# A change to a kernel

A Trainium2 kernel in raw Bass. Each change is traced through the code before it is run; then its result is given, and at the end why.

## The inputs

From the reference program:

~~~python
kernel_name = 'mk_hybrid_d1_jaxref_r4_3046f2'
~~~

The reference program's inputs, by name, type and shape:

~~~text
L0_attn_a_x: float32 [2, 1024, 512]
L0_attn_a_norm_scale: float32 [512]
L0_attn_a_conv_w: float32 [512, 1, 4]
L0_attn_a_conv_b: float32 [512]
L0_attn_a_in_proj_w: float32 [1536, 512]
L0_attn_a_dt_bias: float32 [512]
L0_attn_a_head_mix: float32 [16, 16]
L0_attn_a_out_proj_w: float32 [512, 512]
L0_attn_b_w_qkvz: float32 [6144, 512]
L0_attn_b_w_ba: float32 [32, 512]
L0_attn_b_conv_w: float32 [4096, 4]
L0_attn_b_dt_bias: float32 [16]
L0_attn_b_A_log: float32 [16]
L0_attn_b_norm_weight: float32 [128]
L0_attn_b_w_out: float32 [512, 2048]
L0_ffn_w_gate: float32 [512, 2048]
L0_ffn_w_up: float32 [512, 2048]
L0_ffn_w_down: float32 [2048, 512]
~~~

## The kernel

This version passes the check below. Parts that the changes do not touch are left out, as marked.

~~~python
from contextlib import ExitStack, contextmanager
import concourse.bass as bass
from concourse import mybir
P = 128
LN_EPS = 1e-5
F32 = mybir.dt.float32
U8 = mybir.dt.uint8
F32R = mybir.dt.float32r
BF16 = mybir.dt.bfloat16
ALU = mybir.AluOpType
ACT = mybir.ActivationFunctionType
AX = mybir.AxisListType
@contextmanager
def cleared_semaphores(nc, prefix):
    taken = []
    def sem(name):
        taken.append(nc.alloc_semaphore(f"{prefix}_{name}"))
        return taken[-1]
# ... lines 19 to 40 stand in the diff
    import numpy as np
    r, c = np.arange(P)[:, None], np.arange(P)[None, :]
    joins = [((r // (2 * n) == c // (2 * n)) & ((c // n) % 2 == 1) & ((r // n) % 2 == 0)).astype(np.float32)
             for n in (1, 2, 4, 8, 16, 32, 64)]
    return {"ident": np.eye(P, dtype=np.float32), "upto": (r <= c).astype(np.float32),
            "after": (r > c).astype(np.float32),
            "joins": np.ascontiguousarray(np.stack(joins, 1))}
def decay_mixer(nc, psum, consts, x_in, x_out, w):
    BATCH, N, D = x_in.shape
    KD = D // P
# ... lines 51 to 103 stand in the diff
        s_conv = sem("s_conv")
        s_tap = sem("s_tap")
        s_xc = sem("s_xc")
        s_pdt, s_pv, s_pg, s_pp = sem("s_pdt"), sem("s_pv"), sem("s_pg"), sem("s_pp")
        s_arg = sem("s_arg")
        s_ex = sem("s_ex")
        s_dt = sem("s_dt")
# ... lines 111 to 117 stand in the diff
        s_cd = sem("s_cd")
        s_cexp = sem("s_cexp")
        s_car = sem("s_car")
        s_fin = sem("s_fin")
        s_sig = sem("s_sig")
        s_pm = sem("s_pm")
        s_gm = sem("s_gm")
# ... lines 125 to 382 stand in the diff
    HID = w_gate.shape[1]
    KD = D // P
    TT = 512
    SUB = TT // P
    TILES = ROWS // TT
    R = 4
    BLK = HID // (P * R)
    HALVES = 2
    HB = BLK // HALVES
    STEPS = HALVES * TILES
    W = P * R
    with ExitStack() as ctx:
        def sb(n, shape, dt=F32):
            return ctx.enter_context(nc.sbuf_tensor(f"{name}_{n}", shape, dt))
        sem = ctx.enter_context(cleared_semaphores(nc, name))
        part = nc.dram_tensor(f"{name}_part", (ROWS, D), F32, kind="Internal").ap()
        ident = sb("ident", [P, P])
        mhalf = sb("mhalf", [P, SUB])
# ... lines 401 to 408 left out
        stats = sb("stats", [P, SUB, 6])
        mean2, mean, gap, gap2, var, var_eps = (
            sb(n, [P, SUB]) for n in ("mean2", "mean", "gap", "gap2", "var", "var_eps"))
        rstd = sb("rstd", [P, SUB])
        silu = sb("silu", [P, 2, TT])
# ... lines 414 to 424 left out
        s_x = sem("s_x")
        s_res = sem("s_res")
        s_var = sem("s_var")
        s_half = sem("s_half")
        s_rstd = sem("s_rstd")
        s_ln = sem("s_ln")
        s_xn = sem("s_xn")
        s_tr = sem("s_tr")
        s_xhi = sem("s_xhi")
        s_xlo = sem("s_xlo")
        s_gate = sem("s_gate")
# ... lines 436 to 447 left out
        GATE, UP, DOWN = range(3)
# ... lines 449 to 460 left out
        block = ctx.enter_context(nc.Block())
        @block.sync
        def _(sp):
            def load_piece(q):
                j, kind = pieces[q]
                if q >= 2:
                    sp.wait_ge(s_hi, q - 1)
                    sp.wait_ge(s_lo, q - 1)
                if kind == DOWN:
                    src = w_down.rearrange("(b g r) n -> b g (r n)", g=P, r=R)[j]
                    dst = stage[:, q % 2, :]
                else:
                    src = (w_gate, w_up)[kind].rearrange("(k p) n -> p k n", p=P)[:, :, j * W:(j + 1) * W]
                    dst = stage[:, q % 2, :].rearrange("p (k n) -> p k n", n=W)
                sp.dma_start(dst, src).then_inc(s_piece[q % 2], 16)
            def load_next(t):
                sp.wait_ge(s_xn, SUB * (t + 1))
                sp.dma_start(x_tok[:, :, :], tiles(x_in)[(t + 1) % TILES]).then_inc(s_x, 16)
            def load_sum(t):
                sp.dma_start(x_res[:, :, :], tiles(x_in if t < TILES else part)[t % TILES]).then_inc(s_res, 16)
            def store_sum(t):
                sp.wait_ge(s_sum, SUB * (t + 1))
                sp.dma_start(tiles(part if t < TILES else x_out)[t % TILES], x_res[:, :, :]).then_inc(s_store, 16)
                sp.wait_ge(s_store, 16 * (t + 1))
            def tiles(ap):
                return ap.rearrange("(t s p) d -> t p s d", p=P, s=SUB)
            sp.dma_start(ident[:, :], consts["ident"]).then_inc(s_const, 16)
            sp.dma_start(x_tok[:, :, :], tiles(x_in)[0]).then_inc(s_x, 16)
# ... lines 489 to 504 left out
        def _(pool):
            pool.memset(mhalf[:, :], -0.5).then_inc(s_half, 1)
            pool.wait_ge(s_half, 1)
            def rstd_of(t):
                pool.wait_ge(s_var, t + 1)
                pool.tensor_tensor(rstd[:, :], var[:, :], mhalf[:, :], ALU.pow).then_inc(s_rstd, 1)
            def low_part(q):
                raw, hi, lo = piece(q)
                pool.wait_ge(s_hi, q + 1)
                pool.tensor_tensor(lo, raw, hi, ALU.subtract).then_inc(s_lo, 1)
# ... lines 515 to 526 left out
        def _(act):
            def high_part(q):
                raw, hi, _ = piece(q)
# ... lines 530 to 534 left out
            def to_xT(t):
                for k in range(KD):
                    act.wait_ge(s_tr, KD * t + k + 1)
                    bank = (gate_ps if k < 2 else up_ps)[:, k % 2, :]
# ... lines 539 to 582 left out
        def _(dve):
            LN = SUB + 6
# ... lines 585 to 661 left out
            def transposes(t):
                for i in range(SUB):
                    pe.wait_ge(s_xn, SUB * t + i + 1)
                for k in range(KD):
                    bank = (gate_ps if k < 2 else up_ps)[:, k % 2, :]
                    for i in range(SUB):
                        mm = pe.transpose(bank[:, i * P:(i + 1) * P], xn[:, i, k * P:(k + 1) * P], ident[:, :])
                    mm.then_inc(s_tr, 1)
# ... lines 670 to 730 left out
def delta_mixer(nc, psum, consts, x_in, x_out, w):
    ROWS, D = x_in.shape
    BATCH = 2
    KD = D // P
    SUBS = ROWS // P
    CHUNKS = SUBS // BATCH
    KH = 8
    VH = 16
    PAIRS = CHUNKS // 2
    U = 4
    TAPS = 4
# ... lines 742 to 747 left out
    GROUPS = 4
# ... lines 749 to 751 left out
    with ExitStack() as ctx:
        def sb(n, shape, dt=F32):
            return ctx.enter_context(nc.sbuf_tensor(f"b_{n}", shape, dt))
        sem = ctx.enter_context(cleared_semaphores(nc, "b"))
        ident = sb("ident", [P, P])
        upto = sb("upto", [P, P])
        after = sb("after", [P, P])
# ... lines 759 to 761 left out
        full = sb("full", [P, P])
        joins = sb("joins", [P, len(LEVELS), P])
        new_part = sb("new_part", [P, LV, U * P // 2], U8)
        mhalf = sb("mhalf", [P, U])
# ... lines 766 to 777 left out
        stats = sb("stats", [P, SUBS, 6])
        mean2, mean, gap, gap2, var, var_eps, rstd, mhalf16 = (
            sb(n, [P, SUBS]) for n in ("mean2", "mean", "gap", "gap2", "var", "var_eps", "rstd", "mhalf16"))
        raw = sb("raw", [P, 4, BATCH, HALO + P])
        bank = [t[:, lo:lo + U * P].rearrange("p (u t) -> p u t", t=P) for t in psum for lo in (0, U * P)]
# ... lines 783 to 824 left out
        s_x = [sem(f"x{g}") for g in range(GROUPS)]
        block = ctx.enter_context(nc.Block())
# ... lines 827 to 832 left out
            for tile, src in ((ident, "ident"), (upto, "upto"), (after, "after"),
                              (joins, "joins"), (rows, "rows"), (norm_w, "norm_w"), (w_ba, "w_ba"),
                              (taps_all, "taps")):
# ... lines 836 to 862 left out
            pool.tensor_tensor(rstd[:, :], var[:, :], mhalf16[:, :], ALU.pow).then_inc(s["rstd"], 1)
# ... lines 864 to 866 left out
                pool.sem_inc(s["gate"], 1)
# ... lines 868 to 903 left out
                pool.sem_inc(s["gate"], 1)
# ... lines 905 to 1035 left out
            def project(f, m, n):
                copy_qk_or_v(0, n)
                copy_qk_or_v(1, n)
                first_taps(f, m, n)
                copy_z(f, m, n)
# ... lines 1041 to 1122 left out
            dve.tensor_tensor(var[:, :], var_eps[:, :], gap2[:, :], ALU.add).then_inc(s["var"], 1)
# ... lines 1124 to 1166 left out
            def convolve(f, n, tap):
                for i in range(4):
                    if tap == 1:
                        dve.wait_ge(s["tap"], 4 * n + i + 1)
                    else:
                        dve.wait_ge(s["conv"], 12 * n + 4 * (tap - 2) + i + 1)
                    dve.scalar_tensor_tensor(f.conv[:, i, :, :], raw[:, i, :, tap:tap + P],
                                             taps[:, i, tap:tap + 1], f.conv[:, i, :, :],
                                             ALU.mult, ALU.add).then_inc(s["conv"], 1)
# ... lines 1176 to 1242 left out
                    dve.tensor_copy(f.Tt[0:HP, :, HP:P], f.right[0:HP, :, HP:P]).then_inc(f.s["T"], 1)
# ... lines 1244 to 1268 left out
            def gated(f, m):
                dve.wait_ge(f.s["pod"], m + 1)
                dve.wait_ge(f.s["qss"], U * (m + 1))
                dve.tensor_tensor(f.o[:, :, :], f.right[:, :, :], f.qs[:, :, :], ALU.add).then_inc(f.s["o"], 1)
                dve.wait_ge(f.s["o"], m + 1)
                dve.wait_ge(f.s["zact"], m + 1)
                dve.wait_ge(f.s["pd"], m + 1)
                dve.tensor_tensor(f.xf[:, :, :], f.o[:, :, :], f.z_act[:, :, :], ALU.mult).then_inc(f.s["xf"], 1)
# ... lines 1277 to 1281 left out
            def normalised(f, m):
                dve.wait_ge(f.s["rn"], m + 1)
                dve.tensor_tensor(u4(f.rnq[:, :]), u4(f.rn[:, :]), b4(f.rqs[:, 0:2]), ALU.mult).then_inc(f.s["rnq"], 1)
                dve.wait_ge(f.s["rnq"], m + 1)
                dve.wait_ge(f.s["pd"], m + 1)
                dve.tensor_tensor(f.xn[:, :, :], f.xf[:, :, :],
                                  f.rnq[:, :].rearrange("p (u t) -> p u t", t=1).to_broadcast([P, U, P]), ALU.mult
                                  ).then_inc(f.s["xn"], 1)
            def add_up(f, m, c):
                for b in range(BATCH):
                    dve.wait_ge(f.s["po"], 2 * m + b + 1)
                    dst = acc[:, bass.ds(c + b * CHUNKS, 1), :].rearrange("p c d -> p (c d)")
                    dve.tensor_tensor(dst, dst, flat(f.left if b == 0 else f.right), ALU.add
                                      ).then_inc(f.s["acc"], 1)
# ... lines 1296 to 1373 left out
        def _(pe):
# ... lines 1375 to 1425 left out
            def tokens(f, m):
# ... lines 1427 to 1509 left out
            def project_out(f, m):
                pe.wait_ge(f.s["xnT"], m + 1)
# ... lines 1512 to 1626 left out
def layer_stack(nc, ins, out):
# ... lines 1628 to 1630 left out
    with ExitStack() as ctx:
        psum = [ctx.enter_context(nc.psum_tensor(f"banks_{i}", (P, 1024), F32)) for i in range(4)]
        decay_mixer(nc, psum, ins, ins["x"], x1, ins)
        ffn = (ins["ffn_gate"], ins["ffn_up"], ins["ffn_down"])
        feed_forward(nc, psum, "f1", ins, x1, x2, *ffn)
        delta_mixer(nc, psum, ins, x2, x3, ins)
        feed_forward(nc, psum, "f2", ins, x3, out.rearrange("b n d -> (b n) d"), *ffn)
def _laid_out(i):
    import numpy as np
    heads_a, key_heads = 16, 8
# ... lines 1641 to 1647 stand in the diff
    per_head = [taps[:keys].reshape(key_heads, 1, P, -1), taps[keys:2 * keys].reshape(key_heads, 1, P, -1),
                taps[2 * keys:].reshape(key_heads, 2, P, -1)]
    rows = np.stack([i["L0_attn_b_dt_bias"], i["L0_attn_b_A_log"]])
# ... lines 1651 to 1660 stand in the diff
        "w_ba": ba.transpose(1, 0, 2, 3).reshape(-1, width).T.reshape(tiles, P, -1).transpose(1, 0, 2),
        "b_qkvz": i["L0_attn_b_w_qkvz"].T,
        "b_out": i["L0_attn_b_w_out"].T,
        "taps": np.concatenate(per_head, 1).transpose(2, 0, 1, 3),
    }
def kernel(**inputs):
    import numpy as np
    import concourse.bacc as bacc
    from concourse.bass_utils import run_bass_kernel_spmd
# ... lines 1670 to 1674 left out
    shape = inputs["L0_attn_a_x"].shape
# ... lines 1676 to 1679 left out
~~~

## The check

Each version is built for the chip and then run in the instruction-level simulator with its race detector on. The run must end, and the outputs must be finite and agree with the reference within bounds. A version can fail by a data race, a semaphore race, a deadlock, NaN or inf, wrong values, a read of memory that it has not written, or a refusal by the build. The simulator fills memory that was never written with NaN and refuses most reads of bytes that still belong to an earlier tile.

## Change 1, to the kernel above

~~~diff
--- before.py
+++ after.py
@@ -19,22 +19,28 @@
     yield sem
     nc.clear_and_free_semaphores(taken)
     nc.all_engine_barrier()
+def layer_a_order():
+    import numpy as np
+    heads, head, tiles = 16, 32, 4
+    part = head // (2 * tiles)
+    j, h, half, i = np.meshgrid(np.arange(tiles), np.arange(heads), np.arange(2), np.arange(part), indexing="ij")
+    return (h * head + half * (head // 2) + j * part + i).reshape(-1)
 def layer_a_tables():
     import numpy as np
-    tokens, head = 1024, 32
+    tokens, head, tiles, group = 1024, 32, 4, 8
     inv = (1.0 / 10000.0 ** (np.arange(0, head, 2, dtype=np.float32) / np.float32(head))).astype(np.float32)
     angle = np.arange(tokens, dtype=np.float32)[None, :] * inv[:, None]
-    row = np.arange(P) % (head // 2)
+    row = np.arange(tiles)[None, :] * (group // 2) + (np.arange(P) % (group // 2))[:, None]
     rot = np.zeros((P, P), np.float32)
     for m in range(P):
-        h, e = divmod(m, head)
-        if e < head // 2:
-            rot[h * head + e + head // 2, m] = -1.0
+        h, e = divmod(m, group)
+        if e < group // 2:
+            rot[h * group + e + group // 2, m] = -1.0
         else:
-            rot[h * head + e - head // 2, m] = 1.0
+            rot[h * group + e - group // 2, m] = 1.0
     within = np.ones((P, tokens), np.float32)
     within[:, ::64] = 0.0
-    eye = (np.arange(P)[:, None] % head == np.arange(head)[None, :]).astype(np.float32)
+    eye = (np.arange(P)[:, None] % group == np.arange(group)[None, :]).astype(np.float32)
     return {"ident": np.eye(P, dtype=np.float32), "rot": rot, "cos": np.cos(angle)[row], "sin": np.sin(angle)[row],
             "within": within, "eye_head": eye}
 def layer_b_tables():
@@ -51,53 +57,61 @@
     SUB = N // P
     HALF = N // 2
     TAPS = 4
+    CONV = TAPS - 1
     CH = 64
     NCH = N // CH
+    RMS_EPS = 1e-6
+    LN = SUB + 6
+    EARLY = 6
     with ExitStack() as ctx:
         def sb(n, shape, dt=F32):
             return ctx.enter_context(nc.sbuf_tensor(f"a_{n}", shape, dt))
         sem = ctx.enter_context(cleared_semaphores(nc, "a"))
         ident = sb("ident", [P, P])
         rot = sb("rot", [P, P])
-        cos, sin = sb("cos", [P, N]), sb("sin", [P, N])
+        cos, sin = sb("cos", [P, KD, N]), sb("sin", [P, KD, N])
         within = sb("within", [P, N])
         ones = sb("ones", [P, NCH])
-        mhalf = sb("mhalf", [P, SUB])
+        mhalf = sb("mhalf", [P, 2, SUB])
         w_in = sb("w_in", [P, KD, 3 * D])
         w_out = sb("w_out", [P, KD, D])
-        mix = sb("mix", [P, KD, D])
-        mix_rows = sb("mix_rows", [P, KD, D // 32])
-        eye_head = sb("eye_head", [P, 32])
+        mix = sb("mix", [P, P])
+        mix_rows = sb("mix_rows", [P, 16])
+        eye_head = sb("eye_head", [P, P // 16])
         cols = sb("cols", [P, 3 + TAPS, KD])
         x = sb("x", [P, SUB, D])
         y = sb("y", [P, SUB, D])
         stats = sb("stats", [P, SUB, 6])
-        mean2, mean, gap, gap2, var, var_eps, rstd, msq, msq_eps, rrms = (
-            sb(n, [P, SUB]) for n in ("mean2", "mean", "gap", "gap2", "var", "var_eps", "rstd", "msq", "msq_eps",
-                                      "rrms"))
-        xnT = sb("xnT", [P, KD, TAPS - 1 + N])
+        mean2, gap, gap2, var_sum, var_mean, var = (
+            sb(n, [P, SUB]) for n in ("mean2", "gap", "gap2", "var_sum", "var_mean", "var"))
+        mean, grown, shift = (sb(n, [P, BATCH, SUB]) for n in ("mean", "grown", "shift"))
+        floor = sb("floor", [P, 2, SUB])
+        rs = sb("rs", [P, BATCH, 2, SUB])
+        xnT = sb("xnT", [P, KD, CONV + N])
         xc = sb("xc", [P, KD, N])
         gate = sb("gate", [P, KD, N])
-        final = sb("final", [P, KD, N])
-        arg, ex, dt, dec, decs, grow, fade, fade0, v, va, vb = (
-            sb(n, [P, N]) for n in ("arg", "ex", "dt", "dec", "decs", "grow", "fade", "fade0", "v", "va", "vb"))
+        final = sb("final", [P, 2, N])
+        arg, ex, dt, dec, decs, grow, fade, v, va, vb = (
+            sb(n, [P, N]) for n in ("arg", "ex", "dt", "dec", "decs", "grow", "fade", "v", "va", "vb"))
         cd, cdc, ncd, up, down, seeds, csum, carry = (
             sb(n, [P, NCH]) for n in ("cd", "cdc", "ncd", "up", "down", "seeds", "csum", "carry"))
         ps_dt, ps_v, ps_g, ps_p = banks = psum
+        halves = [slice(0, HALF), slice(HALF, N)]
+        s_first = sem("s_first")
         s_tab = sem("s_tab")
         s_w = sem("s_w")
+        s_cs = [sem(f"s_cs{j}") for j in range(KD)]
+        s_wo = sem("s_wo")
         s_set = sem("s_set")
         s_mix = sem("s_mix")
-        s_x = sem("s_x")
+        s_x = [sem(f"s_x{i}") for i in range(2)]
+        s_xr = sem("s_xr")
         s_ln = sem("s_ln")
         s_var = sem("s_var")
-        s_rstd = sem("s_rstd")
-        s_y = sem("s_y")
-        s_sq = sem("s_sq")
-        s_msq = sem("s_msq")
-        s_rrms = sem("s_rrms")
-        s_xy = sem("s_xy")
+        s_rs = sem("s_rs")
+        s_side = sem("s_side")
         s_yn = sem("s_yn")
+        s_xs = sem("s_xs")
         s_tr = sem("s_tr")
         s_sc = sem("s_sc")
         s_clip = sem("s_clip")
@@ -111,7 +125,6 @@
         s_dec = sem("s_dec")
         s_exps = sem("s_exps")
         s_v = sem("s_v")
-        s_gate = sem("s_gate")
         s_va = sem("s_va")
         s_vb = sem("s_vb")
         s_cum = sem("s_cum")
@@ -125,258 +138,355 @@
         s_po = sem("s_po")
         s_res = sem("s_res")
         s_store = sem("s_store")
-        LN = SUB + 6
-        CONV = TAPS - 1
+        def out_bank(i):
+            tile = (ps_dt, ps_g, ps_p, ps_v)[i // 2]
+            return tile[:, (i % 2) * HALF:(i % 2 + 1) * HALF]
         block = ctx.enter_context(nc.Block())
         @block.sync
         def _(sp):
             xr = x_in.rearrange("b (s p) d -> b p s d", p=P)
             outr = x_out.rearrange("(b s p) d -> b p s d", p=P, b=BATCH)
-            for s in range(2):
-                part = slice(s * SUB // 2, (s + 1) * SUB // 2)
-                sp.dma_start(x[:, part, :], xr[0, :, part, :]).then_inc(s_x, 16)
-            for tile, src in ((ident, "ident"), (cols, "cols"), (within, "within"), (rot, "rot"),
-                              (cos, "cos"), (sin, "sin"), (mix_rows, "mix_rows"), (eye_head, "eye_head")):
-                full = tile[:, :] if len(tile.shape) == 2 else tile[:, :, :]
-                sp.dma_start(full, w[src] if src in w else consts[src]).then_inc(s_tab, 16)
-            sp.dma_start(w_in[:, :, :], w["a_in"].rearrange("(k p) n -> p k n", p=P)).then_inc(s_w, 16)
-            sp.dma_start(w_out[:, :, :], w["a_out"].rearrange("(k p) n -> p k n", p=P)).then_inc(s_w, 16)
+            parts = [slice(0, SUB // 2), slice(SUB // 2, SUB)]
+            def load_y(b):
+                for part, done in zip(parts, s_x):
+                    sp.dma_start(y[:, part, :], xr[b, :, part, :]).then_inc(done, 16)
+            load_y(0)
+            for tile, src in ((ident, "ident"), (cols, "cols")):
+                sp.dma_start(tile[:], w[src] if src in w else consts[src]).then_inc(s_first, 16)
+            for k in range(KD):
+                sp.dma_start(w_in[:, k, :], w["a_in"][k * P:(k + 1) * P, :]).then_inc(s_w, 16)
+            for tile, src in ((rot, "rot"), (within, "within"), (mix_rows, "mix_rows"), (eye_head, "eye_head")):
+                sp.dma_start(tile[:], w[src] if src in w else consts[src]).then_inc(s_tab, 16)
+            for j in range(KD):
+                sp.dma_start(cos[:, j, :], consts["cos"][:, j, :]).then_inc(s_cs[j], 16)
+                sp.dma_start(sin[:, j, :], consts["sin"][:, j, :]).then_inc(s_cs[j], 16)
+                if j == 0:
+                    sp.wait_ge(s_tr, KD)
+                    load_y(1)
+                    sp.dma_start(x[:, :, :], xr[0]).then_inc(s_xr, 16)
+            sp.dma_start(w_out[:, :, :], w["a_out"].rearrange("(k p) n -> p k n", p=P)).then_inc(s_wo, 16)
             for b in range(BATCH):
-                for s in range(2):
-                    part = slice(s * SUB // 2, (s + 1) * SUB // 2)
-                    sp.wait_ge(s_res, SUB * b + (s + 1) * SUB // 2)
+                for part in parts:
+                    sp.wait_ge(s_res, SUB * b + part.stop)
                     sp.dma_start(outr[b][:, part, :], x[:, part, :]).then_inc(s_store, 16)
                 if b < BATCH - 1:
                     sp.wait_ge(s_store, 32 * (b + 1))
-                    for s in range(2):
-                        part = slice(s * SUB // 2, (s + 1) * SUB // 2)
-                        sp.dma_start(x[:, part, :], xr[b + 1, :, part, :]).then_inc(s_x, 16)
+                    sp.dma_start(x[:, :, :], xr[b + 1]).then_inc(s_xr, 16)
             sp.wait_ge(s_store, 32 * BATCH)
         @block.gpsimd
         def _(pool):
-            pool.memset(mhalf[:, :], -0.5).then_inc(s_set, 1)
+            pool.memset(mhalf[:, :, :], -0.5).then_inc(s_set, 1)
             pool.memset(ones[:, :], 1.0).then_inc(s_set, 1)
             pool.memset(carry[:, 0:1], 0.0).then_inc(s_set, 1)
-            pool.memset(xnT[:, :, 0:TAPS - 1], 0.0).then_inc(s_set, 1)
+            pool.memset(xnT[:, :, 0:CONV], 0.0).then_inc(s_set, 1)
             pool.wait_ge(s_set, 4)
-            pool.wait_ge(s_tab, 16 * 8)
-            with pool.Fori(0, BATCH) as b:
-                pool.wait_ge(s_var, b + 1)
-                pool.tensor_tensor(rstd[:, :], var[:, :], mhalf[:, :], ALU.pow).then_inc(s_rstd, 1)
-                pool.wait_ge(s_msq, b + 1)
-                pool.tensor_tensor(rrms[:, :], msq_eps[:, :], mhalf[:, :], ALU.pow).then_inc(s_rrms, 1)
+            def rsqrt_of_variance(b):
+                pool.wait_ge(s_var, 2 * (b + 1))
+                pool.tensor_tensor(rs[:, b, :, :], floor[:, :, :], mhalf[:, :, :], ALU.pow).then_inc(s_rs, 1)
+            rsqrt_of_variance(0)
+            for n in range(BATCH * KD):
+                if n == 0:
+                    rsqrt_of_variance(1)
+                j = n % KD
+                if n < KD:
+                    pool.wait_ge(s_cs[j], 32)
+                pool.wait_ge(s_v, n + 1)
+                pool.wait_ge(s_cum, 3 * n)
+                pool.tensor_tensor(va[:, :], v[:, :], cos[:, j, :], ALU.mult).then_inc(s_va, 1)
+                pool.wait_ge(s_dt, n + 1)
+                pool.wait_ge(s_vb, 2 * n + 2)
+                pool.tensor_tensor(va[:, :], vb[:, :], dt[:, :], ALU.mult).then_inc(s_va, 1)
+        @block.scalar
+        def _(act):
+            def scaled(b, k):
+                act.wait_ge(s_tr, KD * b + k + 1)
+                if b > 0:
+                    act.wait_ge(s_conv, CONV * (KD * (b - 1) + k + 1))
+                act.activation(xnT[:, k, CONV:], (ps_p if b > 0 else banks[k])[:, :], ACT.Copy,
+                               scale=cols[:, 0, k:k + 1]).then_inc(s_sc, 1)
+            def first_tap(b, k):
+                n = b * KD + k
+                act.wait_ge(s_clip, n + 1)
+                act.wait_ge(s_pg, KD * b)
+                act.activation(xc[:, k, :], xnT[:, k, 0:N], ACT.Copy, scale=cols[:, 3, k:k + 1]).then_inc(s_tap, 1)
+            def silu(b, k):
+                n = b * KD + k
+                act.wait_ge(s_conv, CONV * (n + 1))
+                act.activation(xc[:, k, :], xc[:, k, :], ACT.Silu, bias=cols[:, 1, k:k + 1]).then_inc(s_xc, 1)
+            act.wait_ge(s_first, 32)
+            act.wait_ge(s_set, 4)
+            for k in range(KD):
+                scaled(0, k)
+            for k in range(KD):
+                first_tap(0, k)
+            for b in range(BATCH):
+                for k in range(KD):
+                    silu(b, k)
                 for j in range(KD):
                     n = b * KD + j
-                    pool.wait_ge(s_v, n + 1)
-                    pool.wait_ge(s_cum, 3 * n)
-                    pool.tensor_tensor(va[:, :], v[:, :], cos[:, :], ALU.mult).then_inc(s_va, 1)
-                    pool.wait_ge(s_dt, n + 1)
-                    pool.wait_ge(s_vb, 2 * n + 2)
-                    pool.tensor_tensor(va[:, :], vb[:, :], dt[:, :], ALU.mult).then_inc(s_va, 1)
-        @block.scalar
-        def _(act):
-            act.wait_ge(s_tab, 16 * 8)
-            with act.Fori(0, BATCH) as b:
-                for i in range(SUB):
-                    act.wait_ge(s_y, SUB * b + i + 1)
-                    act.wait_ge(s_sq, SUB * b + i)
-                    act.activation(final[:, 0, 0:D], y[:, i, :], ACT.Square,
-                                   accum_out=msq[:, i:i + 1]).then_inc(s_sq, 1)
-                for k in range(KD):
-                    act.wait_ge(s_tr, KD * b + k + 1)
-                    act.activation(xnT[:, k, TAPS - 1:], banks[k][:, :], ACT.Copy,
-                                   scale=cols[:, 0, k:k + 1]).then_inc(s_sc, 1)
-                for k in range(KD):
-                    n = b * KD + k
-                    act.wait_ge(s_clip, n + 1)
-                    act.activation(xc[:, k, :], xnT[:, k, 0:N], ACT.Copy, scale=cols[:, 3, k:k + 1]).then_inc(s_tap, 1)
-                for k in range(KD):
-                    n = b * KD + k
-                    act.wait_ge(s_conv, CONV * (n + 1))
-                    act.activation(xc[:, k, :], xc[:, k, :], ACT.Silu, bias=cols[:, 1, k:k + 1]).then_inc(s_xc, 1)
-                for j in range(KD):
-                    n = b * KD + j
+                    early = {1: (0, 1), 2: (2, 3)}.get(j, ()) if b < BATCH - 1 else ()
                     act.wait_ge(s_arg, n + 1)
                     act.activation(ex[:, :], arg[:, :], ACT.Exp).then_inc(s_ex, 1)
                     act.wait_ge(s_ex, 2 * n + 1)
                     act.activation(ex[:, :], ex[:, :], ACT.Ln, bias=1.0).then_inc(s_ex, 1)
+                    if early:
+                        scaled(b + 1, early[0])
                     act.wait_ge(s_pv, n + 1)
                     act.wait_ge(s_va, 2 * n)
                     act.wait_ge(s_pp, n)
                     act.copy(v[:, :], ps_v[:, :]).then_inc(s_v, 1)
-                    act.wait_ge(s_dec, 3 * n + 3)
-                    act.activation(grow[:, :], decs[:, :], ACT.Exp, scale=-1.0).then_inc(s_exps, 1)
-                    act.activation(fade0[:, :], decs[:, :], ACT.Exp).then_inc(s_exps, 1)
+                    if early:
+                        scaled(b + 1, early[1])
+                    act.wait_ge(s_dec, 2 * n + 2)
+                    act.wait_ge(s_fin, 2 * n)
+                    act.activation(grow[:, :], dec[:, :], ACT.Exp, scale=-1.0).then_inc(s_exps, 1)
                     act.activation(fade[:, :], dec[:, :], ACT.Exp).then_inc(s_exps, 1)
                     act.wait_ge(s_cd, 3 * n + 3)
                     act.activation(up[:, :], ncd[:, :], ACT.Exp, scale=-1.0).then_inc(s_cexp, 1)
                     act.activation(down[:, :], ncd[:, :], ACT.Exp).then_inc(s_cexp, 1)
                     act.wait_ge(s_pg, n + 1)
                     act.wait_ge(s_po, SUB * b)
-                    act.copy(gate[:, j, :], ps_g[:, :]).then_inc(s_gate, 1)
-                act.wait_ge(s_gate, KD * (b + 1))
-                for j in range(KD):
-                    act.activation(gate[:, j, :], gate[:, j, :], ACT.Sigmoid).then_inc(s_sig, 1)
+                    act.activation(gate[:, j, :], ps_g[:, :], ACT.Sigmoid).then_inc(s_sig, 1)
+                if b < BATCH - 1:
+                    for k in range(KD):
+                        first_tap(b + 1, k)
         @block.vector
         def _(dve):
-            dve.wait_ge(s_tab, 16 * 8)
-            dve.wait_ge(s_set, 4)
-            for k in range(KD):
-                dve.tensor_tensor(mix[:, k, :].rearrange("p (m e) -> p m e", e=32),
-                                  mix_rows[:, k, :].rearrange("p (m e) -> p m e", e=1).to_broadcast([P, D // 32, 32]),
-                                  eye_head[:, :].rearrange("p (m e) -> p m e", m=1).to_broadcast([P, D // 32, 32]),
-                                  ALU.mult).then_inc(s_mix, 1)
-            with dve.Fori(0, BATCH) as b:
-                dve.wait_ge(s_x, 32 * (b + 1))
+            def statistics(b):
+                c = LN * b
                 for i in range(SUB):
-                    dve.bn_stats(stats[:, i, :], x[:, i, :]).then_inc(s_ln, 1)
-                c = LN * b + SUB
-                dve.wait_ge(s_ln, c)
+                    if i % (SUB // 2) == 0:
+                        dve.wait_ge(s_x[i // (SUB // 2)], 16 * (b + 1))
+                    dve.bn_stats(stats[:, i, :], y[:, i, :]).then_inc(s_ln, 1)
+                dve.wait_ge(s_ln, c + SUB)
                 dve.tensor_tensor(mean2[:, :], stats[:, :, 1], stats[:, :, 4], ALU.add).then_inc(s_ln, 1)
                 dve.tensor_tensor(gap[:, :], stats[:, :, 1], stats[:, :, 4], ALU.subtract).then_inc(s_ln, 1)
-                dve.tensor_tensor(var[:, :], stats[:, :, 2], stats[:, :, 5], ALU.add).then_inc(s_ln, 1)
-                dve.wait_ge(s_ln, c + 3)
-                dve.tensor_scalar(mean[:, :], mean2[:, :], 0.5, None, ALU.mult).then_inc(s_ln, 1)
+                dve.tensor_tensor(var_sum[:, :], stats[:, :, 2], stats[:, :, 5], ALU.add).then_inc(s_ln, 1)
+                dve.wait_ge(s_ln, c + SUB + 3)
+                dve.tensor_scalar(mean[:, b, :], mean2[:, :], 0.5, None, ALU.mult).then_inc(s_ln, 1)
                 dve.scalar_tensor_tensor(gap2[:, :], gap[:, :], 0.25, gap[:, :], ALU.mult, ALU.mult).then_inc(s_ln, 1)
-                dve.tensor_scalar(var_eps[:, :], var[:, :], 1.0 / D, LN_EPS, ALU.mult, ALU.add).then_inc(s_ln, 1)
-                dve.wait_ge(s_ln, c + 6)
-                dve.tensor_tensor(var[:, :], var_eps[:, :], gap2[:, :], ALU.add).then_inc(s_var, 1)
-                dve.wait_ge(s_tr, KD * b)
-                dve.wait_ge(s_rstd, b + 1)
+                dve.tensor_scalar(var_mean[:, :], var_sum[:, :], 1.0 / D, None, ALU.mult).then_inc(s_ln, 1)
+                dve.wait_ge(s_ln, c + SUB + 6)
+                dve.tensor_tensor(var[:, :], var_mean[:, :], gap2[:, :], ALU.add).then_inc(s_side, 1)
+                dve.wait_ge(s_side, 3 * b + 1)
+                dve.tensor_scalar(floor[:, 0, :], var[:, :], LN_EPS, None, ALU.add).then_inc(s_var, 1)
+                dve.tensor_scalar(floor[:, 1, :], var[:, :], 1.0 + RMS_EPS, RMS_EPS * LN_EPS, ALU.mult, ALU.add
+                                  ).then_inc(s_var, 1)
+            def normalised(b):
+                dve.wait_ge(s_rs, b + 1)
                 for i in range(SUB):
-                    dve.tensor_scalar(y[:, i, :], x[:, i, :], mean[:, i:i + 1], rstd[:, i:i + 1],
-                                      ALU.subtract, ALU.mult).then_inc(s_y, 1)
-                dve.wait_ge(s_y, SUB * (b + 1))
+                    dve.tensor_scalar(y[:, i, :], y[:, i, :], mean[:, b, i:i + 1], rs[:, b, 1, i:i + 1],
+                                      ALU.subtract, ALU.mult).then_inc(s_yn, 1)
+            def residual_terms(b):
+                dve.tensor_scalar(grown[:, b, :], rs[:, b, 0, :], 1.0, None, ALU.add).then_inc(s_side, 1)
+                dve.scalar_tensor_tensor(shift[:, b, :], mean[:, b, :], -1.0, rs[:, b, 0, :], ALU.mult, ALU.mult
+                                         ).then_inc(s_side, 1)
+            def residual(b):
+                dve.wait_ge(s_side, 3 * (b + 1))
+                dve.wait_ge(s_xr, 16 * (b + 1))
                 for i in range(SUB):
-                    dve.tensor_tensor(x[:, i, :], x[:, i, :], y[:, i, :], ALU.add).then_inc(s_xy, 1)
-                dve.wait_ge(s_sq, SUB * (b + 1))
-                dve.tensor_scalar(msq_eps[:, :], msq[:, :], 1.0 / D, 1e-6, ALU.mult, ALU.add).then_inc(s_msq, 1)
-                dve.wait_ge(s_xy, SUB * (b + 1))
-                dve.wait_ge(s_rrms, b + 1)
-                for i in range(SUB):
-                    dve.tensor_scalar(y[:, i, :], y[:, i, :], rrms[:, i:i + 1], None, ALU.mult).then_inc(s_yn, 1)
-                def clip(k):
-                    xk = xnT[:, k, TAPS - 1:]
-                    dve.wait_ge(s_sc, b * KD + k + 1)
-                    dve.tensor_scalar(xk, xk, -60000.0, 60000.0, ALU.max, ALU.min).then_inc(s_clip, 1)
-                clip(0)
-                for k in range(KD):
-                    n = b * KD + k
-                    if k + 1 < KD:
-                        clip(k + 1)
-                    dve.wait_ge(s_tap, n + 1)
-                    for tap in range(1, TAPS):
-                        if tap > 1:
-                            dve.wait_ge(s_conv, CONV * n + tap - 1)
-                        dve.scalar_tensor_tensor(xc[:, k, :], xnT[:, k, tap:tap + N], cols[:, 3 + tap, k:k + 1],
-                                                 xc[:, k, :], ALU.mult, ALU.add).then_inc(s_conv, 1)
+                    dve.tensor_scalar(x[:, i, :], x[:, i, :], grown[:, b, i:i + 1], shift[:, b, i:i + 1],
+                                      ALU.mult, ALU.add).then_inc(s_xs, 1)
+            def clip(b, k):
+                xk = xnT[:, k, CONV:]
+                dve.wait_ge(s_sc, b * KD + k + 1)
+                dve.tensor_scalar(xk, xk, -60000.0, 60000.0, ALU.max, ALU.min).then_inc(s_clip, 1)
+            def convolve(b, k):
+                n = b * KD + k
+                dve.wait_ge(s_tap, n + 1)
+                for tap in range(1, TAPS):
+                    if tap > 1:
+                        dve.wait_ge(s_conv, CONV * n + tap - 1)
+                    dve.scalar_tensor_tensor(xc[:, k, :], xnT[:, k, tap:tap + N], cols[:, 3 + tap, k:k + 1],
+                                             xc[:, k, :], ALU.mult, ALU.add).then_inc(s_conv, 1)
+            def gated(b, m):
+                n = b * KD + m
+                dve.wait_ge(s_sig, n + 1)
+                dve.wait_ge(s_pm, n + 1)
+                dve.tensor_tensor(gate[:, m, :], ps_v[:, :], gate[:, m, :], ALU.mult).then_inc(s_gm, 1)
+            def add_up(b, tiles):
+                dve.wait_ge(s_xs, SUB * (b + 1))
+                for i in tiles:
+                    dve.wait_ge(s_po, SUB * b + i + 1)
+                    dve.tensor_tensor(x[:, i, :], x[:, i, :], out_bank(i), ALU.add).then_inc(s_res, 1)
+            def scan(b, j):
+                n = b * KD + j
+                dve.wait_ge(s_pdt, n + 1)
+                dve.tensor_scalar(arg[:, :], ps_dt[:, :], cols[:, 2, j:j + 1], 20.0, ALU.add, ALU.min).then_inc(s_arg, 1)
+                if b < BATCH - 1 and j == 0:
+                    normalised(b + 1)
+                    residual_terms(b)
+                    residual_terms(b + 1)
+                if j == 1:
+                    residual(b)
+                if b < BATCH - 1 and j > 1:
+                    clip(b + 1, 2 * j - 4)
+                    clip(b + 1, 2 * j - 3)
+                dve.wait_ge(s_ex, 2 * n + 2)
+                dve.wait_ge(s_va, 2 * n)
+                dve.tensor_scalar(dt[:, :], ex[:, :], 0.001, 2.0, ALU.max, ALU.min).then_inc(s_dt, 1)
+                dve.wait_ge(s_dt, n + 1)
+                dve.tensor_tensor_scan(decs[:, :], within[:, :], dt[:, :], 0.0, ALU.mult, ALU.subtract).then_inc(s_dec, 1)
+                dve.wait_ge(s_dec, 2 * n + 1)
+                dve.tensor_scalar(dec[:, :], decs[:, :], -20.0, 0.0, ALU.max, ALU.min).then_inc(s_dec, 1)
+                dve.wait_ge(s_dec, 2 * n + 2)
+                dve.tensor_tensor_scan(cd[:, :], ones[:, :], dec[:, CH - 1:N:CH], 0.0, ALU.mult, ALU.add).then_inc(s_cd, 1)
+                dve.wait_ge(s_cd, 3 * n + 1)
+                dve.tensor_scalar(cdc[:, :], cd[:, :], -80.0, 0.0, ALU.max, ALU.min).then_inc(s_cd, 1)
+                dve.wait_ge(s_cd, 3 * n + 2)
+                dve.tensor_scalar(ncd[:, :], cdc[:, :], cdc[:, 0:1], -20.0, ALU.subtract, ALU.max).then_inc(s_cd, 1)
+                dve.wait_ge(s_pp, n + 1)
+                dve.wait_ge(s_cs[j], 32)
+                dve.tensor_tensor(vb[:, :], ps_p[:, :], sin[:, j, :], ALU.mult).then_inc(s_vb, 1)
+                dve.wait_ge(s_vb, 2 * n + 1)
+                dve.wait_ge(s_va, 2 * n + 1)
+                dve.tensor_tensor(vb[:, :], vb[:, :], va[:, :], ALU.add).then_inc(s_vb, 1)
+                if j > 0:
+                    gated(b, j - 1)
+                dve.wait_ge(s_exps, 2 * n + 2)
+                dve.wait_ge(s_va, 2 * n + 2)
+                dve.tensor_tensor(vb[:, :], grow[:, :], va[:, :], ALU.mult).then_inc(s_cum, 1)
+                dve.wait_ge(s_cum, 3 * n + 1)
+                dve.tensor_tensor_scan(grow[:, :], within[:, :], vb[:, :], 0.0, ALU.mult, ALU.add).then_inc(s_cum, 1)
+                dve.wait_ge(s_cum, 3 * n + 2)
+                if n >= 2:
+                    dve.wait_ge(s_pm, n - 1)
+                out = final[:, j % 2, :]
+                dve.tensor_tensor(out, fade[:, :], grow[:, :], ALU.mult).then_inc(s_cum, 1)
+                dve.wait_ge(s_cum, 3 * n + 3)
+                dve.wait_ge(s_cexp, 2 * n + 2)
+                dve.tensor_tensor(seeds[:, :], out[:, CH - 1:N:CH], up[:, :], ALU.mult).then_inc(s_car, 1)
+                dve.wait_ge(s_car, 3 * n + 1)
+                dve.tensor_tensor_scan(csum[:, :], ones[:, :], seeds[:, :], 0.0, ALU.mult, ALU.add).then_inc(s_car, 1)
+                dve.wait_ge(s_car, 3 * n + 2)
+                dve.tensor_tensor(carry[:, 1:], csum[:, :NCH - 1], down[:, 1:], ALU.mult).then_inc(s_car, 1)
+                dve.wait_ge(s_car, 3 * n + 3)
+                dve.tensor_tensor(vb[:, :].rearrange("p (c t) -> p c t", t=CH),
+                                  fade[:, :].rearrange("p (c t) -> p c t", t=CH),
+                                  carry[:, :].rearrange("p (c t) -> p c t", t=1).to_broadcast([P, NCH, CH]),
+                                  ALU.mult).then_inc(s_fin, 1)
+                dve.wait_ge(s_fin, 2 * n + 1)
+                dve.tensor_tensor(out, out, vb[:, :], ALU.add).then_inc(s_fin, 1)
+                dve.wait_ge(s_fin, 2 * n + 2)
+            statistics(0)
+            normalised(0)
+            dve.wait_ge(s_first, 32)
+            dve.wait_ge(s_set, 4)
+            clip(0, 0)
+            for k in range(KD):
+                if k + 1 < KD:
+                    clip(0, k + 1)
+                convolve(0, k)
+            statistics(1)
+            dve.wait_ge(s_tab, 64)
+            dve.tensor_tensor(mix[:, :].rearrange("p (m e) -> p m e", m=16),
+                              mix_rows[:, :].rearrange("p (m e) -> p m e", e=1).to_broadcast([P, 16, P // 16]),
+                              eye_head[:, :].rearrange("p (m e) -> p m e", m=1).to_broadcast([P, 16, P // 16]),
+                              ALU.mult).then_inc(s_mix, 1)
+            for b in range(BATCH):
                 for j in range(KD):
-                    n = b * KD + j
-                    dve.wait_ge(s_pdt, n + 1)
-                    dve.tensor_scalar(arg[:, :], ps_dt[:, :], cols[:, 2, j:j + 1], 20.0,
-                                      ALU.add, ALU.min).then_inc(s_arg, 1)
-                    dve.wait_ge(s_ex, 2 * n + 2)
-                    dve.wait_ge(s_va, 2 * n)
-                    dve.tensor_scalar(dt[:, :], ex[:, :], 0.001, 2.0, ALU.max, ALU.min).then_inc(s_dt, 1)
-                    dve.wait_ge(s_dt, n + 1)
-                    dve.tensor_tensor_scan(decs[:, :], within[:, :], dt[:, :], 0.0,
-                                           ALU.mult, ALU.subtract).then_inc(s_dec, 1)
-                    dve.wait_ge(s_dec, 3 * n + 1)
-                    dve.tensor_scalar(dec[:, :], decs[:, :], -20.0, 0.0, ALU.max, ALU.min).then_inc(s_dec, 1)
-                    dve.wait_ge(s_dec, 3 * n + 2)
-                    dch = dec[:, :].rearrange("p (c t) -> p c t", t=CH)
-                    dve.tensor_tensor(decs[:, :].rearrange("p (c t) -> p c t", t=CH), dch,
-                                      dch[:, :, 0:1].to_broadcast([P, NCH, CH]), ALU.subtract).then_inc(s_dec, 1)
-                    dve.tensor_tensor_scan(cd[:, :], ones[:, :], dec[:, CH - 1:N:CH], 0.0,
-                                           ALU.mult, ALU.add).then_inc(s_cd, 1)
-                    dve.wait_ge(s_cd, 3 * n + 1)
-                    dve.tensor_scalar(cdc[:, :], cd[:, :], -80.0, 0.0, ALU.max, ALU.min).then_inc(s_cd, 1)
-                    dve.wait_ge(s_cd, 3 * n + 2)
-                    dve.tensor_scalar(ncd[:, :], cdc[:, :], cdc[:, 0:1], -20.0,
-                                      ALU.subtract, ALU.max).then_inc(s_cd, 1)
-                    dve.wait_ge(s_pp, n + 1)
-                    dve.tensor_tensor(vb[:, :], ps_p[:, :], sin[:, :], ALU.mult).then_inc(s_vb, 1)
-                    dve.wait_ge(s_vb, 2 * n + 1)
-                    dve.wait_ge(s_va, 2 * n + 1)
-                    dve.tensor_tensor(vb[:, :], vb[:, :], va[:, :], ALU.add).then_inc(s_vb, 1)
-                    dve.wait_ge(s_exps, 3 * n + 3)
-                    dve.wait_ge(s_va, 2 * n + 2)
-                    dve.tensor_tensor(vb[:, :], grow[:, :], va[:, :], ALU.mult).then_inc(s_cum, 1)
-                    dve.wait_ge(s_cum, 3 * n + 1)
-                    dve.tensor_tensor_scan(grow[:, :], within[:, :], vb[:, :], 0.0, ALU.mult, ALU.add).then_inc(s_cum, 1)
-                    dve.wait_ge(s_cum, 3 * n + 2)
-                    dve.tensor_tensor(final[:, j, :], fade0[:, :], grow[:, :], ALU.mult).then_inc(s_cum, 1)
-                    dve.wait_ge(s_cum, 3 * n + 3)
-                    dve.wait_ge(s_cexp, 2 * n + 2)
-                    dve.tensor_tensor(seeds[:, :], final[:, j, CH - 1:N:CH], up[:, :], ALU.mult).then_inc(s_car, 1)
-                    dve.wait_ge(s_car, 3 * n + 1)
-                    dve.tensor_tensor_scan(csum[:, :], ones[:, :], seeds[:, :], 0.0, ALU.mult, ALU.add).then_inc(s_car, 1)
-                    dve.wait_ge(s_car, 3 * n + 2)
-                    dve.tensor_tensor(carry[:, 1:], csum[:, :NCH - 1], down[:, 1:], ALU.mult).then_inc(s_car, 1)
-                    dve.wait_ge(s_car, 3 * n + 3)
-                    dve.tensor_tensor(vb[:, :].rearrange("p (c t) -> p c t", t=CH),
-                                      fade[:, :].rearrange("p (c t) -> p c t", t=CH),
-                                      carry[:, :].rearrange("p (c t) -> p c t", t=1).to_broadcast([P, NCH, CH]),
-                                      ALU.mult).then_inc(s_fin, 1)
-                    dve.wait_ge(s_fin, 2 * n + 1)
-                    dve.tensor_tensor(final[:, j, :], final[:, j, :], vb[:, :], ALU.add).then_inc(s_fin, 1)
-                    dve.wait_ge(s_fin, 2 * n + 2)
-                for m in range(KD):
-                    dve.wait_ge(s_sig, KD * b + m + 1)
-                    dve.wait_ge(s_pm, KD * b + m + 1)
-                    dve.tensor_tensor(gate[:, m, :], banks[m][:, :], gate[:, m, :], ALU.mult).then_inc(s_gm, 1)
-                for i in range(SUB):
-                    dve.wait_ge(s_po, SUB * b + i + 1)
-                    bank = banks[i // 2][:, (i % 2) * HALF:(i % 2 + 1) * HALF]
-                    dve.tensor_tensor(x[:, i, :], x[:, i, :], bank, ALU.add).then_inc(s_res, 1)
-                dve.wait_ge(s_res, SUB * (b + 1))
+                    scan(b, j)
+                gated(b, KD - 1)
+                if b < BATCH - 1:
+                    convolve(b + 1, 0)
+                    add_up(b, range(EARLY))
+                    convolve(b + 1, 1)
+                    add_up(b, range(EARLY, SUB))
+                    for k in range(2, KD):
+                        convolve(b + 1, k)
+                else:
+                    add_up(b, range(SUB))
+            dve.wait_ge(s_res, SUB * BATCH)
         @block.tensor
         def _(pe):
-            halves = [slice(0, HALF), slice(HALF, N)]
+            def weights(group, j, k):
+                return w_in[:, k, group * D + j * P:group * D + (j + 1) * P]
             def project(bank, group, j, done):
                 for hs in halves:
                     for k in range(KD):
-                        mm = pe.matmul(bank[:, hs], w_in[:, k, group * D + j * P:group * D + (j + 1) * P],
-                                       xc[:, k, hs], start=(k == 0), stop=(k == KD - 1))
+                        mm = pe.matmul(bank[:, hs], weights(group, j, k), xc[:, k, hs], start=(k == 0), stop=(k == KD - 1))
                 mm.then_inc(done, 1)
-            pe.wait_ge(s_tab, 16 * 8)
-            pe.wait_ge(s_w, 32)
-            pe.wait_ge(s_mix, KD)
-            with pe.Fori(0, BATCH) as b:
+            def project_first(b):
+                for k in range(KD):
+                    pe.wait_ge(s_xc, KD * b + k + 1)
+                    pe.wait_ge(s_w, 16 * (k + 1))
+                    for group, (bank, done) in enumerate(((ps_dt, s_pdt), (ps_v, s_pv), (ps_g, s_pg))):
+                        for hs in halves:
+                            mm = pe.matmul(bank[:, hs], weights(group, 0, k), xc[:, k, hs],
+                                           start=(k == 0), stop=(k == KD - 1))
+                        if k == KD - 1:
+                            mm.then_inc(done, 1)
+            def transposes(b, k, n):
+                pe.wait_ge(s_vb, 2 * n - 1)
+                pe.wait_ge(s_yn, SUB * (b + 1))
+                pe.wait_ge(s_sc, KD * b + k)
+                for i in range(SUB):
+                    mm = pe.transpose(ps_p[:, i * P:(i + 1) * P], y[:, i, k * P:(k + 1) * P], ident[:, :])
+                mm.then_inc(s_tr, 1)
+            def rotated(n):
+                pe.wait_ge(s_v, n + 1)
+                pe.wait_ge(s_vb, 2 * n)
+                pe.wait_ge(s_tab, 64)
+                for hs in halves:
+                    mm = pe.matmul(ps_p[:, hs], rot[:, :], v[:, hs], start=True, stop=True)
+                mm.then_inc(s_pp, 1)
+            def mixed(n):
+                pe.wait_ge(s_mix, 1)
+                pe.wait_ge(s_fin, 2 * (n + 1))
+                for hs in halves:
+                    mm = pe.matmul(ps_v[:, hs], mix[:, :], final[:, n % 2, hs], start=True, stop=True)
+                mm.then_inc(s_pm, 1)
+            def out_part(i, k):
+                return pe.matmul(out_bank(i), gate[:, k, i * P:(i + 1) * P], w_out[:, k, :],
+                                 start=(k == 0), stop=(k == KD - 1))
+            pe.wait_ge(s_first, 32)
+            for i in range(SUB):
+                pe.wait_ge(s_yn, i + 1)
+                for k in range(KD):
+                    mm = pe.transpose(banks[k][:, i * P:(i + 1) * P], y[:, i, k * P:(k + 1) * P], ident[:, :])
+                    if i == SUB - 1:
+                        mm.then_inc(s_tr, 1)
+            pe.wait_ge(s_sc, KD)
+            for b in range(BATCH):
                 pe.wait_ge(s_res, SUB * b)
-                pe.wait_ge(s_yn, SUB * (b + 1))
-                for k in range(KD):
-                    for i in range(SUB):
-                        mm = pe.transpose(banks[k][:, i * P:(i + 1) * P], y[:, i, k * P:(k + 1) * P], ident[:, :])
-                    mm.then_inc(s_tr, 1)
-                pe.wait_ge(s_xc, KD * (b + 1))
                 for j in range(KD):
                     n = b * KD + j
-                    pe.wait_ge(s_arg, n)
-                    project(ps_dt, 0, j, s_pdt)
-                    pe.wait_ge(s_v, n)
-                    project(ps_v, 1, j, s_pv)
-                    pe.wait_ge(s_gate, n)
-                    project(ps_g, 2, j, s_pg)
-                    pe.wait_ge(s_v, n + 1)
-                    pe.wait_ge(s_vb, 2 * n)
-                    for hs in halves:
-                        mm = pe.matmul(ps_p[:, hs], rot[:, :], v[:, hs], start=True, stop=True)
-                    mm.then_inc(s_pp, 1)
-                pe.wait_ge(s_gate, KD * (b + 1))
-                pe.wait_ge(s_fin, 2 * KD * (b + 1))
-                for m in range(KD):
-                    for hs in halves:
-                        for k in range(KD):
-                            mm = pe.matmul(banks[m][:, hs], mix[:, k, m * P:(m + 1) * P], final[:, k, hs],
-                                           start=(k == 0), stop=(k == KD - 1))
-                    mm.then_inc(s_pm, 1)
-                pe.wait_ge(s_gm, KD * (b + 1))
-                for i in range(SUB):
-                    bank = banks[i // 2][:, (i % 2) * HALF:(i % 2 + 1) * HALF]
+                    early = {1: (0, 1), 2: (2, 3)}.get(j, ()) if b < BATCH - 1 else ()
+                    if j == 0:
+                        project_first(b)
+                    else:
+                        pe.wait_ge(s_arg, n)
+                        project(ps_dt, 0, j, s_pdt)
+                        if early:
+                            transposes(b + 1, early[0], n)
+                        pe.wait_ge(s_v, n)
+                        pe.wait_ge(s_gm, n - 1)
+                        project(ps_v, 1, j, s_pv)
+                        if early:
+                            transposes(b + 1, early[1], n)
+                        pe.wait_ge(s_sig, n)
+                        project(ps_g, 2, j, s_pg)
+                    if early:
+                        pe.wait_ge(s_sc, KD * (b + 1) + early[1] + 1)
+                    rotated(n)
+                    if j > 0:
+                        mixed(n - 1)
+                n = KD * (b + 1)
+                pe.wait_ge(s_wo, 16)
+                pe.wait_ge(s_arg, n)
+                pe.wait_ge(s_sig, n)
+                pe.wait_ge(s_vb, 2 * n - 1)
+                for k in range(KD - 1):
+                    pe.wait_ge(s_gm, n - KD + k + 1)
+                    for i in range(EARLY):
+                        out_part(i, k)
+                mixed(n - 1)
+                pe.wait_ge(s_gm, n)
+                for i in range(EARLY):
+                    out_part(i, KD - 1).then_inc(s_po, 1)
+                for i in range(EARLY, SUB):
                     for k in range(KD):
-                        mm = pe.matmul(bank, gate[:, k, i * P:(i + 1) * P], w_out[:, k, :],
-                                       start=(k == 0), stop=(k == KD - 1))
+                        mm = out_part(i, k)
                     mm.then_inc(s_po, 1)
 def feed_forward(nc, psum, name, consts, x_in, x_out, w_gate, w_up, w_down):
     ROWS, D = x_in.shape
@@ -1641,7 +1751,9 @@
     width = i["L0_attn_a_in_proj_w"].shape[1]
     tiles = width // P
     column = lambda a: a.reshape(tiles, P, -1)
-    cols = np.concatenate([column(i[f"L0_attn_a_{n}"]) for n in ("norm_scale", "conv_b", "dt_bias", "conv_w")], 2)
+    order = layer_a_order()
+    cols = np.concatenate([column(i["L0_attn_a_norm_scale"]), column(i["L0_attn_a_conv_b"]),
+                           column(i["L0_attn_a_dt_bias"][order]), column(i["L0_attn_a_conv_w"])], 2)
     ba = i["L0_attn_b_w_ba"].reshape(key_heads, 2, 2, width)
     taps = i["L0_attn_b_conv_w"]
     keys = key_heads * P
@@ -1651,10 +1763,9 @@
     return {
         "x": i["L0_attn_a_x"],
         "cols": cols.transpose(1, 2, 0),
-        "mix_rows": np.repeat(i["L0_attn_a_head_mix"], width // heads_a, axis=0).reshape(tiles, P, heads_a)
-        .transpose(1, 0, 2),
-        "a_in": i["L0_attn_a_in_proj_w"].T,
-        "a_out": i["L0_attn_a_out_proj_w"].T,
+        "mix_rows": np.repeat(i["L0_attn_a_head_mix"], P // heads_a, axis=0),
+        "a_in": i["L0_attn_a_in_proj_w"].reshape(3, width, width)[:, order].reshape(3 * width, width).T,
+        "a_out": i["L0_attn_a_out_proj_w"][:, order].T,
         "ffn_gate": i["L0_ffn_w_gate"], "ffn_up": i["L0_ffn_w_up"], "ffn_down": i["L0_ffn_w_down"],
         "rows": np.broadcast_to(rows[None], (P, *rows.shape)),
         "norm_w": i["L0_attn_b_norm_weight"].reshape(P, 1),
~~~

### Trace

1. Hunks in order.
   - Host tables: `layer_a_order`, and `cos`/`sin` become [128, 4, 1024]; `rot` and `eye_head` go by groups of 8.
   - Buffers: `mix` shrinks to [P, P], `final` to two slots, `fade0` and `xy` go; `floor`, `rs`, `grown`, `shift` and `var_mean` are new.
   - Semaphores: `s_first`, `s_cs[j]`, `s_wo`, `s_x[0..1]`, `s_xr`, `s_rs`, `s_side` and `s_xs` are new; `s_gate` and `s_rstd` go.
   - sync: `y` is loaded for statistics, `x` later for the residual, and `w_in` in four DMAs on `s_w`.
   - gpsimd: one `pow` per batch over `floor`; then the `va` work.
   - scalar: `scaled`, `first_tap` and `silu`, with batch 1 work inside batch 0.
   - vector: rebuilt as `statistics`, `normalised`, `residual`, `scan`, `gated` and `add_up`.
   - tensor: transposes of batch 1 into `ps_p` during batch 0, and `mixed` as one matmul into `ps_v`.
   - Last hunks: weights and `dt_bias` permuted by `order`.

2. Constants: BATCH = 2, N = 1024, D = 512, KD = 4, SUB = 8, HALF = 512. Large SBUF sums per partition: cos+sin 32768, w_in 24576, w_out 8192, x+y 32768, xnT 16432, xc 16384, gate 16384, final 8192, ten [P, N] tiles 40960, within 4096. That is 200752 bytes, plus about 3 KB of small tiles. The Trainium skill page on SBUF gives about 208 KiB usable, 212992 bytes, so it fits by more than 5 KiB.

3. Permutation: tile j holds, for each of 16 heads, 4 low and 4 high rows of the rotary pair. Column m of `rot` pairs e with e+4 in its group of 8, and the `cos` row is 4j + (m % 4), the same as `order` gives. `mix_rows` repeats each head 8 times and `eye_head` matches m % 8, so a head mix stays inside one tile. `a_in`, `a_out` and `dt_bias` follow the same order. The layout is consistent.

4. Arithmetic: `floor[:, 1] = var * (1 + 1e-6) + 1e-6 * 1e-5`. Normalising by rstd, then by the RMS with epsilon 1e-6, gives 1/sqrt(var + 1e-6(var + 1e-5)), which is this. The residual x + (x - mean) * rstd is x * (1 + rstd) - mean * rstd, as `grown` and `shift` have it. Without `fade0`, `grow` = exp(-dec) reaches at most exp(20), finite in fp32.

5. Start of the vector queue for b = 0. `statistics(0)` waits `s_x[0] >= 16` and `s_x[1] >= 16`, then `s_ln` 8, 11, 14. SUB + 6 = 14 = LN, so the next base agrees. Then `var` raises `s_side` to 1 and `dve.wait_ge(s_side, 3 * b + 1)` asks for 1: it passes. Two increments take `s_var` to 2, gpsimd waits `2 * (b + 1)` = 2, and `s_rs` becomes 1. `normalised(0)` runs and `s_yn` reaches 8.

6. PE and scalar for b = 0: each bank gets its eight transposes, `s_tr` reaches 4, and `scaled(0, k)` takes `s_sc` to 4. `clip(0, 0)` waits 1, and so on. `first_tap(0, k)` waits `s_clip` k+1; `pe` has `s_pg >= 0` nothing to satisfy. `convolve(0, k)` takes `s_conv` to 12. `load_y(1)` waits `s_tr >= 4`, and those transposes are the last readers of `y`. The vector queue reaches `statistics(1)`.

7. Question: is `s_w` a sound per-k signal? Four DMAs increment it and `project_first` waits `16 * (k + 1)`. The Trainium skill's DMA page says that two DMAs in flight on one semaphore can meet a wait for the earlier with increments of the later. So the waits at 16, 32 and 48 do not identify which slice landed. By the time `silu(0, 0)` has run, all four loads may well be in. This is a possible race, depending on timing and on how the checker orders DMAs; the other partial loads here use separate semaphores or full totals.

8. `statistics(1)`: `s_x` waits are 32 on each semaphore, each with two DMAs in total, and `load_y(1)` supplies them. `s_ln` targets are 22, 25, 28, met by its own fourteen increments. Then `var` raises `s_side` from 1 to 2. The next line asks for `3 * b + 1` = 4.

9. Question: who else raises `s_side`? The increments printed are the `var` line in `statistics` and the two lines of `residual_terms`. `residual_terms(0)` and `residual_terms(1)` are called only inside `scan(b, j)` under `if b < BATCH - 1 and j == 0`. That is `scan(0, 0)`, which the vector queue issues after `statistics(1)`, after the `mix` product, inside the final loop. No other engine raises `s_side`.

10. So at the wait the value is 2, the need is 4, and the missing increments are queued behind the wait on the same engine. The skill says that VectorE is strict FIFO, so nothing later can slip ahead. The base 3 per batch would suit the order statistics, residual terms, statistics; the order written is statistics(0), statistics(1), residual_terms(0), residual_terms(1). The same miscount shows in `residual(0)`, which waits for 3, while both of its terms are finished only at 4.

11. The rest stalls with it. `s_var` stays 2, so gpsimd stops in `rsqrt_of_variance(1)` at `s_var >= 4`, before any `va`. `s_mix` is never raised. PE finishes `project_first(0)`, but scalar then waits `s_arg >= 1`, which only `scan(0, 0)` gives. PE stops at `s_v >= 1`.

12. Remaining places, briefly. In batch 0 at j = 1, `transposes(1, 0, 1)` waits `s_vb >= 1` and `s_sc >= 4`, and scalar takes `s_tr` 5 in the matching order; that handshake has no cycle. `final` slots are guarded by `s_pm >= n - 1`, and `ps_v` by `s_gm`. `xc` rewriting in batch 1 waits `s_pg >= 4`. None of this is reached.

13. Ranking: the `s_side` wait of `statistics(1)` can never be met, on any schedule; the shared `s_w` is a schedule-dependent hazard met at about the same time, and could be reported instead if the detector treats it strictly. The forecast is a hang of the vector queue at `s_side >= 4`, with every other engine waiting behind it.

Verdict before the run: it deadlocks (chance of passing: 2 in 100).

### Result

The version failed with a semaphore race.

~~~text
SemaphoreRace: PE (I-950) waits for semaphore $102 a_s_w >= 16, which can be met by SP (I-56) (incremented it to 16) and also by SP (I-59) (incremented it to 64): on hardware the wait may pass after either.
~~~

## Trying a fix

Step 7 found it: `a_s_w >= 16` at PE I-950 can be met by SP I-56, at 16, or I-59, at 64, so each slice needs its own semaphore. Steps 9 and 10 hold too: both `s_side` waits need counts in the written order.

~~~diff
--- before.py
+++ after.py
@@ -100,5 +100,5 @@
         s_first = sem("s_first")
         s_tab = sem("s_tab")
-        s_w = sem("s_w")
+        s_w = [sem(f"s_w{k}") for k in range(KD)]
         s_cs = [sem(f"s_cs{j}") for j in range(KD)]
         s_wo = sem("s_wo")
@@ -155,5 +155,5 @@
                 sp.dma_start(tile[:], w[src] if src in w else consts[src]).then_inc(s_first, 16)
             for k in range(KD):
-                sp.dma_start(w_in[:, k, :], w["a_in"][k * P:(k + 1) * P, :]).then_inc(s_w, 16)
+                sp.dma_start(w_in[:, k, :], w["a_in"][k * P:(k + 1) * P, :]).then_inc(s_w[k], 16)
             for tile, src in ((rot, "rot"), (within, "within"), (mix_rows, "mix_rows"), (eye_head, "eye_head")):
                 sp.dma_start(tile[:], w[src] if src in w else consts[src]).then_inc(s_tab, 16)
@@ -269,5 +269,5 @@
                 dve.wait_ge(s_ln, c + SUB + 6)
                 dve.tensor_tensor(var[:, :], var_mean[:, :], gap2[:, :], ALU.add).then_inc(s_side, 1)
-                dve.wait_ge(s_side, 3 * b + 1)
+                dve.wait_ge(s_side, b + 1)
                 dve.tensor_scalar(floor[:, 0, :], var[:, :], LN_EPS, None, ALU.add).then_inc(s_var, 1)
                 dve.tensor_scalar(floor[:, 1, :], var[:, :], 1.0 + RMS_EPS, RMS_EPS * LN_EPS, ALU.mult, ALU.add
@@ -283,5 +283,5 @@
                                          ).then_inc(s_side, 1)
             def residual(b):
-                dve.wait_ge(s_side, 3 * (b + 1))
+                dve.wait_ge(s_side, 3 * BATCH)
                 dve.wait_ge(s_xr, 16 * (b + 1))
                 for i in range(SUB):
@@ -410,5 +410,5 @@
                 for k in range(KD):
                     pe.wait_ge(s_xc, KD * b + k + 1)
-                    pe.wait_ge(s_w, 16 * (k + 1))
+                    pe.wait_ge(s_w[k], 16)
                     for group, (bank, done) in enumerate(((ps_dt, s_pdt), (ps_v, s_pv), (ps_g, s_pg))):
                         for hs in halves:
~~~

Each `s_w[k]` gets one load of 16, so its wait names one slice; three more semaphores are taken. `statistics` now asks `s_side` for 1 and 2, its own counts. `residual` asks for 6, which 2 + 4 increments reach in `scan(0, 0)`, before `residual(0)` in `scan(0, 1)`. Nothing waits on a later increment of its own queue. The remaining risk is a fault in batch 1 that the early stop hid, or the numerical bounds. Chance of passing: 82 in 100.

The patched version passed the check.

The run confirms that the patched version passes, though it was not run on a chip. The `s_w` part is a cure: each count of 16 now belongs to one slice, and the four separate loads and waits remain. The try says that each slice needs its own semaphore, but that is not the only remedy: one wait for all 64 before the first matmul would also end the race, at the price of holding the first slice's matmuls for all four loads. The `s_side` lines were not tested alone. `residual(0)` asks for 6 where 4 would do, so it also waits for `residual_terms(1)`, which the same queue issued earlier.

## Why change 1 failed

A partial total of a semaphore that several unordered DMAs raise names none of them: the Trainium skill's DMA page has each transfer's engines finish independently. Only the full total, 64 here, is sound. Before the change `w_in` was one DMA, sharing `s_w` with `w_out`, and `pe.wait_ge(s_w, 32)` asked for the full total of both.

The result on a chip could be wrong: a matmul may read part of `w_in[:, 0, :]` before it lands. How often this would happen was not measured.

The trace in hindsight. Step 7 found the deciding lines and rule, then softened them: "By the time `silu(0, 0)` has run, all four loads may well be in." Likely arrival is not an order.

Step 13 went wrong: it put the hazard as "met at about the same time" and ranked the hang first. "Schedule-dependent" is true of the bytes that a chip would read, but not of the ambiguity of the wait. PE reaches its `s_w` wait once `s_xc >= 1`, which `silu(0, 0)` gives. On the scalar queue that follows every `first_tap(0, k)`, so it needs the clips up to `clip(0, 3)`, which the vector queue issues after `convolve(0, 1)`. `statistics(1)` comes later and is not a prerequisite; a hang shows only once everything stops.

The `s_side` fault of steps 8 to 10 stands by the arithmetic: 2 against 4. No run reported it, since the first stopped at the race and the patched version mends both faults at once.

Step 6 names `pe` for the `s_pg` wait; `first_tap` has `act.wait_ge(s_pg, KD * b)`. Step 1 lists `xy` among the buffers that go; the diff removes no such buffer, only the semaphore `s_xy`. Step 1 also calls `mixed` one matmul; it issues one for each half.

To carry over. When several DMAs raise one semaphore, check for each wait on a partial total that every increment it does not count is ordered after the wait or after the increments that it counts; and when two faults are found, ask which the execution meets first, since a later deadlock does not hide an earlier ambiguous wait.
